# A change to a kernel

A Trainium2 kernel in raw Bass. Each change is traced through the code before it is run; then its result is given, and at the end why.

## The inputs

The reference program's inputs, by name, type and shape:

~~~text
x: float32 [50000, 128]
src: int32 [25000]
dst: int32 [25000]
edge_attr_64: float32 [25000, 64]
edge_weight: float32 [25000]
L0_gnn_W1: float32 [128, 128]
L0_gnn_b1: float32 [128]
L0_gnn_W2: float32 [128, 128]
L0_gnn_b2: float32 [128]
L1_gnn_Wqk: float32 [128, 128]
L1_gnn_bqk: float32 [128]
L1_gnn_Wv: float32 [128, 128]
L1_gnn_bv: float32 [128]
L1_gnn_Wo: float32 [128, 128]
L1_gnn_bo: float32 [128]
L1_gnn_gamma: float32 [128]
L1_gnn_beta: float32 [128]
L2_gnn_We1: float32 [320, 32]
L2_gnn_be1: float32 [32]
L2_gnn_We2: float32 [32, 128]
L2_gnn_be2: float32 [128]
L2_gnn_Wn1: float32 [256, 64]
L2_gnn_bn1: float32 [64]
L2_gnn_Wn2: float32 [64, 128]
L2_gnn_bn2: float32 [128]
L3_gnn_W: float32 [128, 128]
L3_gnn_b: float32 [128]
L3_gnn_gamma: float32 [128]
L3_gnn_beta: float32 [128]
~~~

## The kernel

This version passes the check below. Parts that the changes do not touch are left out, as marked.

~~~python
import math
from contextlib import ExitStack, contextmanager
import concourse.bass as bass
from concourse import mybir
F32 = mybir.dt.float32
BF16 = mybir.dt.bfloat16
F16 = mybir.dt.float16
I32 = mybir.dt.int32
ALU = mybir.AluOpType
ACT = mybir.ActivationFunctionType
AX_X = mybir.AxisListType.X
P = 128
D = 128
N = 50000
E = 25000
HEDGES = 10000
G = 4
NT = 200
# ... lines 19 to 21 left out
NHI, LO_BITS, NLO = 98, 9, 512
NN = NHI * NLO
# ... lines 24 to 30 left out
ZERO = 3200
XC = 2560
# ... lines 33 to 39 stand in the diff
K_LAST = K_EDGE + NT
# ... lines 41 to 49 left out
def pipeline(eng, n, parts, slots=2):
# ... lines 51 to 71 left out
def bounded(eng, count, *parts):
    with eng.Fori(0, count - 1, 2) as i:
        for part in parts:
            part(i, 0)
            part(i + 1, 1)
def bounded_from(eng, first, count, *parts):
    with eng.Fori(first, count - 1, 2) as i:
        for part in parts:
            part(i, 0)
            part(i + 1, 1)
# ... lines 82 to 114 left out
def build(nc, t, debug):
    root = ExitStack()
    with root:
# ... lines 118 to 123 stand in the diff
        sum_d = dram("sum_d", (NGE * P, G * P))
        src_d = dram("src_d", (EP,))
# ... lines 126 to 132 left out
        def sb(name, shape, dt=F32, ctx=root):
            return ctx.enter_context(nc.sbuf_tensor(f"{name}_{stage[0]}", shape, dt))
        def sem(name):
            return nc.alloc_semaphore(f"{name}_{stage[0]}")
# ... lines 137 to 141 left out
        K = sb("K", [P, K_COLS])
        ident = K[:, K_ID:K_ID + P]
        last_row = K[:, K_LAST:K_LAST + 1]
        edge_no = K[:, K_EDGE:K_EDGE + NT]
# ... lines 146 to 150 left out
        dstI = sb("dstI", [P, NT], I32)
# ... lines 152 to 155 left out
        ginv_dst = sb("ginv_dst", [P, NT])
        rg_dst = sb("rg_dst", [P, NT])
# ... lines 158 to 160 left out
        he_last = [sb("he_last0", [P, D]), sb("he_last1", [P, D])]
# ... lines 162 to 166 left out
        W = {n: sb("w_" + n, [P, D]) for n in
             ("W1", "W2", "Wvo", "We1a", "We1b", "We1c", "We2", "Wn1a", "Wn1b", "Wn2", "W3")}
        Wscore = sb("Wscore", [P, D + 1])
        urow = sb("urow", [1, 2 * TW])
        R = {n: sb("r_" + n, [P, D]) for n in ("b1", "b2", "bo", "bvo", "gamma", "beta", "bgamma", "bbeta", "b3")}
        C = {n: sb("c_" + n, [P, 1]) for n in ("be1", "be2", "bn1", "bqk", "bv")}
# ... lines 173 to 175 left out
        bank = [root.enter_context(nc.psum_tensor(f"bank{i}", [P, 512], F32)) for i in range(8)]
        passed = {n: sem("passed_" + n) for n in ("pool", "dve", "act", "pe", "sp")}
        def hold(name, eng, s, value):
            eng.wait_ge(s, value)
            eng.sem_inc(passed[name], 1)
        def rows_of(table, g, width, first=0):
# ... lines 182 to 222 left out
        def gather(pool, out, table, index, s):
            pool.indirect_dma_start(out=out, out_offset=None, in_=table,
                                    in_offset=bass.IndirectOffsetOnAxis(ap=index, axis=0)).then_inc(s, 16)
        def groups_of_low(eng):
            return eng.value_load(low_groups[0:1, 0:1], min_val=4, max_val=NGE)
        def steps_behind(eng):
            return eng.value_load(low_groups[0:1, 1:2], min_val=2, max_val=NH - 20)
        def pre_count(g, s, dmas):
            return (g - s) * (8 * dmas) + 16 * dmas
        with phase() as c:
# ... lines 233 to 235 left out
            rows = sb("rows", [NT // 2, 3, 2, P], I32, c)
            rowsF = sb("rowsF", [NT // 2, 4, 2, P], F32, c)
            wq, wv, wo, wqT, wvT = (sb(f"ld_{n}", [P, D], F32, c) for n in ("q", "v", "o", "qT", "vT"))
            tmpF, nextF = (sb(n, [P, NT], F32, c) for n in ("tmpF", "nextF"))
# ... lines 240 to 242 left out
            before = sb("before", [NT // 2, 2], I32, c)
# ... lines 244 to 248 left out
            deg = {n: sb("deg_" + n, [NHI, NLO], F32, c) for n in ("s", "h", "d")}
            a = {n: sb("a_" + n, [NHI, NLO], F32, c) for n in ("x", "y", "w", "root")}
# ... lines 251 to 258 stand in the diff
            mask = combine = sb("mask", [P, 2, G, G * P], F32, c)
# ... lines 260 to 271 left out
            add = sb("add", [P, 2, G, D], F32, c)
            junk = sb("junk", [P, G * P], F32, c)
            later = sb("later", [P, 3, G], F32, c)
# ... lines 275 to 286 stand in the diff
                    "loads", "zeroed", "zero_ready", "vec", "columns_ps", "columns_in", "weights_ps", "act_link", "rows_out",
                    "x_copied", "hot_ready", "lows_ready", "hot_used", "deg_ready", "root_ready", "totals_ready", "offsets_ps",
                    "meta_ready", "meta_out", "groups_ready", "cols_ready", "cols_ps", "set_up", "firsts_ready"))
            ms_in = [sem(f"ms_in{s}") for s in range(2)]
            q = [{n: sem(f"c{conv}_{n}") for n in (
# ... lines 292 to 295 left out
            er_in, bc_in, sums_out, sums_back, bcd_in, bcs_in = (
                [[sem(f"c{conv}_{n}{s}") for s in range(2)] for conv in range(2)]
                for n in ("er_in", "bc_in", "sums_out", "sums_back", "bcd_in", "bcs_in"))
            group_sums, he_bank, comb_bank, side = [bank[3], bank[4]], [bank[3], bank[4]], [bank[5], bank[6]], bank[7]
# ... lines 300 to 309 left out
            plan = [(wq[:, :], t["L1_gnn_Wqk"]), (wv[:, :], t["L1_gnn_Wv"]), (wo[:, :], t["L1_gnn_Wo"]),
# ... lines 311 to 321 left out
            plan += [(R[dst][:, :], t[n].partition_broadcast(P)) for dst, n in
                     (("b1", "L0_gnn_b1"), ("b2", "L0_gnn_b2"), ("bo", "L1_gnn_bo"), ("gamma", "L1_gnn_gamma"),
# ... lines 324 to 331 stand in the diff
            with nc.Block() as block:
                @block.sync
                def _(sp):
                    for dst, src in first_plan:
                        sp.dma_start(dst, src, allow_slow_non_contiguous=True).then_inc(first_loads, 16)
                    sp.dma_start(K0[:, :], t["consts"][:, K_COLS:K_COLS + Z_COLS]).then_inc(k0_in, 16)
                    for dst, src in plan[10:20]:
                        sp.dma_start(dst, src, allow_slow_non_contiguous=True).then_inc(loads, 16)
# ... lines 340 to 342 left out
                    for dst, src in plan[20:]:
                        sp.dma_start(dst, src, allow_slow_non_contiguous=True).then_inc(loads, 16)
                    sp.wait_ge(groups_ready, 1)
                    n = groups_of_low(sp)
                    sp.wait_ge(set_up, 1)
# ... lines 348 to 352 left out
                    def stages(conv):
# ... lines 354 to 365 left out
                        def load_back(g, s):
# ... lines 367 to 373 left out
                            sp.dma_start(bcs[:, s, :], src_d[bass.ds(g * (G * P), G * P)].partition_broadcast(P)).then_inc(
# ... lines 375 to 386 stand in the diff
                            store_sums(i - 2, 0)
# ... lines 388 to 391 left out
                        store_sums(n - 2, 0)
# ... lines 393 to 409 stand in the diff
                    nc.gpsimd.memset(base[:, :], math.e)
                    nc.gpsimd.memset(eps[:, :], EPS).then_inc(zero_ready, 1)
                    nc.gpsimd.memset(high_rows[:, :, :], 1.0).then_inc(zero_ready, 1)
                    nc.gpsimd.memset(carry[:, :, :, :], 0.0).then_inc(zero_ready, 1)
                    nc.gpsimd.memset(meta[:, :, :], 0.0).then_inc(zero_ready, 1)
                    pool.wait_ge(src_ready, 1)
                    def gathering(conv):
                        e = q[conv]
                        def gathers(g, s):
                            pool.wait_ge(e["h_ready"], g + 1)
                            nc.gpsimd.tensor_copy(ix[:, s, :], srcI[:, bass.ds(g * G, G)]).then_inc(e["ix_ready"], 1)
                            hold("pool", pool, e["ix_ready"], g + 1)
# ... lines 422 to 430 stand in the diff
                    pool.wait_ge(groups_ready, 1)
                    n = groups_of_low(pool)
                    pool.wait_ge(set_up, 1)
# ... lines 434 to 459 left out
                def _(pe):
                    pe.wait_ge(first_loads, 16 * len(first_plan))
# ... lines 462 to 466 left out
                    last.then_inc(columns_ps, 1)
# ... lines 468 to 486 stand in the diff
                    def sources(ready, b, of_low=False):
                        pe.wait_ge(hot_ready, ready)
                        pe.wait_ge(lows_ready, ready)
                        for j in range(G):
                            last = nc.tensor.matmul(bank[0][0:NHI, :], hot[:, b, j, 0:NHI], lows[:, b, j, :], start=False, stop=False,
                                                    skip_group_check=True)
                            if of_low:
                                last = nc.tensor.matmul(bank[1][0:NHI, :], hot[:, b, j, NHI:], lows[:, b, j, :], start=False,
                                                        stop=False, skip_group_check=True)
                        last.then_inc(hot_used, 1)
                    def destinations(ready, b):
                        pe.wait_ge(col_ready, ready)
                        for j in range(G):
                            last = nc.tensor.matmul(bank[2][0:NHI, :], hot[:, b, j, 0:NHI], lows[:, b, j, :], start=False, stop=False,
                                                    skip_group_check=True)
                        last.then_inc(col_used, 1)
                    def stages(conv):
# ... lines 504 to 507 left out
                        def sums(g, s):
# ... lines 509 to 516 left out
                            last.then_inc(e["sums_ps"], 1)
# ... lines 518 to 525 stand in the diff
                        if conv == 0:
                            bounded(pe, n, sums)
                        else:
# ... lines 529 to 534 stand in the diff
                            nc.tensor.matmul(side[:, D:D + 1], edge_cols[:, 1, :], ones[:, 0:1], start=True, stop=True)
                        nc.tensor.matmul(side[:, 0:D], edgesT[:, :, :].rearrange("p b r -> p (b r)"), weight[conv][:, :], start=True,
# ... lines 537 to 551 left out
                        def combined(g, s):
                            pe.wait_ge(e["he_ready"], g + 2)
                            pe.wait_ge(e["combine_ready"], g + 3)
                            pe.wait_ge(e["add_ready"], g + 1)
# ... lines 556 to 558 left out
                                                            he[:, s, k, :], start=k == 0, stop=k == j)
# ... lines 560 to 592 stand in the diff
                                last = nc.tensor.matmul(side[:, 256:256 + D],
# ... lines 594 to 600 stand in the diff
                    stages(0)
                    stages(1)
                @block.scalar
                def _(act):
                    act.preload_act_table(ACT.Sqrt)
                    act.sem_inc(q[0]["h_ready"], 2)
                    act.sem_inc(lows_ready, 3)
# ... lines 608 to 627 stand in the diff
                            last = nc.scalar.activation(lows[:, b, j, :], iota[:, :], ACT.Sign,
                                                        bias=split["ls"][:, bass.ds(at * G + j, 1)])
                        last.then_inc(lows_ready, 1)
                    def stages(conv):
# ... lines 632 to 636 left out
                        act.sem_inc(e["add_ready"], 2)
                        def relus(g, s):
                            if conv == 0:
                                signs(g * 2, 4, g, 5)
                                act.wait_ge(e["mixed"], g + 1)
                                nc.scalar.activation(root[:, s, :], tmp[:, s, 2, :], ACT.Sqrt, bias=eps[:, :],
                                                     scale=1.0 / D).then_inc(e["rooted"], 1)
                            act.wait_ge(e["scaled"], g + 1)
                            act.wait_ge(e["sums_ps"], g + 1)
                            if conv == 0:
                                for j in range(G):
                                    last = nc.scalar.activation(h[:, s, j, :], er[:, s, j, :], ACT.Relu, bias=nb[:, s, j:j + 1],
                                                                scale=rs[:, s, j:j + 1])
# ... lines 650 to 654 left out
                        def sums(g, s):
                            act.wait_ge(e["sums_ps"], g + 3)
                            hold("act", act, sums_out[conv][s], (g - s) * 8 + 16)
                            nc.scalar.activation(edgesT[:, 0, bass.ds(g, 1)], group_sums[s][:, 0:1], ACT.Copy)
# ... lines 659 to 664 stand in the diff
                            for j in range(G):
                                last = nc.scalar.activation(he[:, s, j, :], he_bank[j // 2][:, (j % 2) * TW:(j % 2) * TW + D], ACT.Copy,
                                                            scale=binv[:, s, j:j + 1])
                            last.then_inc(e["he_ready"], 1)
                        def additions(g, s):
                            act.wait_ge(e["comb_ps"], g + 3)
                            hold("act", act, e["landed"], g + 1)
                            if conv == 0:
                                last = nc.scalar.activation(add[:, s, :, :], comb_bank[s][:, :].rearrange("p (j f) -> p j f", j=G),
                                                            ACT.Copy)
                            else:
                                for j in range(G):
                                    last = nc.scalar.activation(add[:, s, j, :], comb_bank[s][:, j * P:(j + 1) * P], ACT.Copy,
# ... lines 678 to 684 stand in the diff
                                signed(g, s, 0)
                            additions(g, s)
# ... lines 687 to 700 stand in the diff
                def _(dve):
                    count = [0]
                    def link(ins):
                        count[0] += 1
                        ins.then_inc(vec, 1)
                        dve.wait_ge(vec, count[0])
# ... lines 707 to 714 left out
                    dve.sem_inc(col_ready, 3)
                    dve.wait_ge(first_loads, 16 * len(first_plan))
                    nc.vector.tensor_copy(rowsF[:, 0:3, :, :], rows[:, :, :, :]).then_inc(columns_in, 1)
                    dve.wait_ge(columns_ps, 1)
                    nc.vector.tensor_copy(srcI[:, :], columns[0]).then_inc(src_ready, 1)
# ... lines 720 to 741 left out
                    def halves(whole, hi, lo):
                        link(nc.vector.tensor_single_scalar(tmpI[:, :], whole[:, :], LO_BITS, ALU.arith_shift_right))
                        link(nc.vector.tensor_copy(split[hi][:, 0:NT], tmpI[:, :]))
                        link(nc.vector.tensor_single_scalar(tmpI[:, :], whole[:, :], NLO - 1, ALU.bitwise_and))
                        link(nc.vector.tensor_copy(split[lo][:, 0:NT], tmpI[:, :]))
# ... lines 747 to 751 left out
                    link(nc.vector.tensor_scalar(cnt[:, :], cnt[:, :], -5.0, float(NH), ALU.mult, ALU.add))
# ... lines 753 to 766 stand in the diff
                        link(nc.vector.tensor_copy(out_row[:, :], nextF[:, :]))
                        link(nc.vector.tensor_scalar(tmpF[:, :], dstF[:, 1:NT + 1], float(N), None, ALU.is_lt))
# ... lines 769 to 773 left out
                    def sources(k, b, at, free, of_low=False):
                        dve.wait_ge(hot_used, k + free)
                        for j in range(G):
                            for part, hi in enumerate(("hs", "hl") if of_low else ("hs",)):
                                last = nc.vector.tensor_scalar(hot[:, b, j, part * NHI:(part + 1) * NHI], iota[:, 0:NHI],
                                                               split[hi][:, bass.ds(at * G + j, 1)], None, ALU.is_equal)
                        last.then_inc(hot_ready, 1)
                    def destinations(k, b, free):
                        dve.wait_ge(col_used, k + free)
                        for j in range(G):
                            at = bass.ds(k * G + j, 1)
# ... lines 785 to 809 stand in the diff
                        dve.wait_ge(root_ready, 1)
                        link(nc.vector.reciprocal(a["root"][:, :], a["root"][:, :]))
                        link(nc.vector.tensor_tensor(a["w"][:, :], a["w"][:, :], a["root"][:, :], ALU.mult))
# ... lines 813 to 825 stand in the diff
                        link(nc.vector.tensor_copy(deg["d"][:, :], bank[2][0:NHI, :]))
                        link(nc.vector.memset(a["y"][:, :], 1.0))
                        link(nc.vector.tensor_tensor_scan(z, a["y"][:, :], deg["d"][:, :], 0.0, ALU.mult, ALU.add))
                        nc.vector.tensor_copy(totals[:, :], z[:, NLO - 1:NLO]).then_inc(totals_ready, 1)
# ... lines 830 to 838 left out
                        link(nc.vector.tensor_scalar(a["x"][:, :], node[:, :], float(N), None, ALU.is_lt))
                        link(nc.vector.tensor_scalar(a["y"][:, :], a["y"][:, :], -1.0, 1.0, ALU.mult, ALU.add))
# ... lines 841 to 847 stand in the diff
                    def stages(conv):
# ... lines 849 to 869 left out
                        def scales(g, s):
                            dve.wait_ge(e["rooted"], g + 1)
                            nc.vector.reciprocal(rs[:, s, :], root[:, s, :]).then_inc(e["inverted"], 1)
                            dve.wait_ge(e["inverted"], g + 1)
# ... lines 874 to 889 stand in the diff
# ... lines 890 to 907 left out
                            if conv == 0:
# ... lines 909 to 925 stand in the diff
# ... lines 926 to 929 left out
                            if conv == 0:
# ... lines 931 to 940 left out
                                nc.vector.tensor_tensor(later[:, 2, :], dump[:, :], now, ALU.subtract).then_inc(e["later_link"], 1)
# ... lines 942 to 958 left out
                        def inverted(g, s):
                            dve.wait_ge(e["he_ps"], g + 3)
                            for b in range(2):
                                last = nc.vector.tensor_tensor(
                                    binv[:, s, 2 * b:2 * b + 2], he_bank[b][:, D:D + TW + 1:TW],
                                    counts[:, bass.ds(g * G + 2 * b, 2)], ALU.add)
                            last.then_inc(e["count_link"], 1)
                            dve.wait_ge(e["count_link"], g + 1)
                            nc.vector.reciprocal(binv[:, s, :], binv[:, s, :]).then_inc(e["binv_ready"], 1)
# ... lines 968 to 977 stand in the diff
                                addressed(g - 1, 1 - s)
                            counted(g, s)
                            inverted(g, s)
# ... lines 981 to 983 left out
# ... lines 984 to 1008 stand in the diff
# ... lines 1009 to 1013 left out
        S = 4
# ... lines 1015 to 1618 left out
        with phase() as c:
# ... lines 1620 to 1622 left out
            B = 2 * G
# ... lines 1624 to 1968 left out
~~~

## The check

Each version is built for the chip and then run in the instruction-level simulator with its race detector on. The run must end, and the outputs must be finite and agree with the reference within bounds. A version can fail by a data race, a semaphore race, a deadlock, NaN or inf, wrong values, a read of memory that it has not written, or a refusal by the build. The simulator fills memory that was never written with NaN and refuses most reads of bytes that still belong to an earlier tile.

## Change 1, to the kernel above

~~~diff
--- before.py
+++ after.py
@@ -33,7 +33,7 @@
 TW = 132
 RW = 260
 EPS = 1e-5
-M_ONE, M_INDEX, M_GINV, M_Q, M_BARE, M_ROOT, M_DINV, M_CHIGH = range(8)
+M_ONE, M_INDEX, M_GINV, M_Q, M_BARE, M_ROOT = range(6)
 V_SUM, V_COUNT = 2 * D, 2 * D + 1
 K_ID = 0
 K_EDGE = K_ID + P
@@ -118,6 +118,7 @@
         def dram(name, shape):
             return nc.dram_tensor(name, shape, F32, kind="ExternalOutput" if debug else "Internal").ap()
         meta_d = dram("meta_d", (NN, 8))
+        dc_d = dram("dc_d", (NN, 2))
         sum1_d = dram("sum1_d", (ZERO * (NGE + 12), D))
         x1_d = dram("x1_d", (2 * XC * (NGE + 6), D))
         n_d = dram("n_d", (NN, XW))
@@ -251,8 +252,8 @@
             a["z"] = sb("a_z", [NHI, NLO + 1], F32, c)
             totals = sb("totals", [NHI, 1], F32, c)
             meta = sb("meta", [NHI, NLO, 8], F32, c)
-            low = sb("low", [P, NT], F32, c)
-            last_low = sb("last_low", [P, NT], F32, c)
+            low = ginv_dst
+            last_low = rg_dst
             bc, bcd, bcs = (sb(n, [P, 2, G * P], F32, c) for n in ("bc", "bcd", "bcs"))
             ix = sb("ix", [P, 2, G], I32, c)
             er, h = (sb(n, [P, 2, G, D], F32, c) for n in ("er", "h"))
@@ -275,12 +276,13 @@
             to = sb("to", [P, 2, G], I32, c)
             to_all = sb("to_all", [P, NT], I32, c)
             dump = sb("dump", [P, G], F32, c)
-            ms = sb("ms", [P, 2, G, 8], F32, c)
+            ms = sb("ms", [P, 2, G, 2], F32, c)
+            dc = sb("dc", [NHI, NLO, 2], F32, c)
             dinv = sb("dinv", [P, NT], F32, c)
             last_cols = sb("last_cols", [P, 2 * G], F32, c)
             weight = [W["W1"], W["W2"]]
-            first_loads, k0_in, src_ready, col_ready, col_used = (sem(n) for n in (
-                "first_loads", "k0_in", "src_ready", "col_ready", "col_used"))
+            first_loads, k0_in, src_ready, col_ready, col_used, low_in, dc_ready, dc_out = (sem(n) for n in (
+                "first_loads", "k0_in", "src_ready", "col_ready", "col_used", "low_in", "dc_ready", "dc_out"))
             loads, zeroed, zero_ready, vec, columns_ps, columns_in, weights_ps, act_link, rows_out, x_copied, \
                 hot_ready, lows_ready, hot_used, deg_ready, root_ready, totals_ready, offsets_ps, meta_ready, meta_out, \
                 groups_ready, cols_ready, cols_ps, set_up, firsts_ready = (sem(n) for n in (
@@ -324,8 +326,10 @@
                       ("beta", "L1_gnn_beta"), ("bgamma", "L3_gnn_gamma"), ("bbeta", "L3_gnn_beta"), ("b3", "L3_gnn_b"))]
             def pieces(ap, rows=4):
                 return ap.rearrange("(a b c) f -> b a (c f)", a=2, c=rows)
-            def clear(eng, first, count, rows=4):
-                eng.dma_start(pieces(sum1_d[bass.ds(first, count), :], rows), pieces(t["x"][N:N + count, :], rows)).then_inc(zeroed, 16)
+            def clear(eng, first, count, rows=5):
+                zeros = meta[0:80, 0:rows * (D // 8), :].rearrange("p l m -> p (l m)")
+                eng.dma_start(sum1_d[bass.ds(first, count), :].rearrange("(p b c) f -> p b (c f)", p=80, c=rows),
+                              zeros.unsqueeze(1).to_broadcast([80, count // (80 * rows), rows * D])).then_inc(zeroed, 16)
             def copy_x(eng, to_first, from_first, count):
                 eng.dma_start(pieces(x1_d[bass.ds(to_first, count), :]), pieces(t["x"][bass.ds(from_first, count), :])).then_inc(
                     x_copied, 16)
@@ -375,12 +379,13 @@
                                 bcs_in[conv][s], 16)
                         def behind(i, b):
                             if conv == 0:
-                                clear(sp, n * ZERO + (i * (ZERO // 5) + 6 * ZERO), ZERO // 5)
+                                clear(sp, n * ZERO + (i * (ZERO // 5) + 6 * ZERO), ZERO // 5, 4)
                             else:
                                 copy_x(sp, n * (2 * XC) + i * (2 * XC // 5), ((n * 5 + i) % NH) * (2 * XC // 5), 2 * XC // 5)
                         load_bc(0, 0)
                         load_bc(1, 1)
                         if conv == 0:
+                            clear(sp, 4 * ZERO, ZERO)
                             clear(sp, 5 * ZERO, ZERO)
                         with sp.Fori(2, n - 1, 2) as i:
                             load_bc(i, 0)
@@ -393,17 +398,22 @@
                         store_sums(n - 1, 1)
                         bounded(sp, m, behind)
                         bounded_from(sp, 2, n, load_back)
-                        sp.wait_ge(meta_ready, conv + 1)
-                        sp.dma_start(meta_d.rearrange("(p l) m -> p (l m)", p=NHI),
-                                     meta[:, :, :].rearrange("p l m -> p (l m)")).then_inc(meta_out, 16)
-                        if conv == 0:
+                        if conv == 1:
+                            sp.wait_ge(meta_ready, 1)
+                            sp.dma_start(meta_d.rearrange("(p l) m -> p (l m)", p=NHI),
+                                         meta[:, :, :].rearrange("p l m -> p (l m)")).then_inc(meta_out, 16)
+                        else:
+                            sp.wait_ge(dc_ready, 1)
+                            sp.dma_start(dc_d.rearrange("(p l) m -> p (l m)", p=NHI),
+                                         dc[:, :, :].rearrange("p l m -> p (l m)")).then_inc(dc_out, 16)
                             sp.wait_ge(firsts_ready, 1)
                             sp.dma_start(first_d.rearrange("(a r p) -> r a p", a=2, p=P), firsts[:, :, :]).then_inc(rows_out, 16)
                     stages(0)
                     stages(1)
                     hold("sp", sp, zeroed, n * 16 + m * 16 + 96)
                     hold("sp", sp, x_copied, n * 16 + m * 16)
-                    sp.wait_ge(meta_out, 32)
+                    sp.wait_ge(meta_out, 16)
+                    sp.wait_ge(dc_out, 16)
                     sp.wait_ge(rows_out, 48)
                 @block.gpsimd
                 def _(pool):
@@ -422,9 +432,9 @@
                             for j in range(G):
                                 gather(pool, er[:, s, j, :], t["x"] if conv == 0 else sum1_d[0:NN + G * P, :], ix[:, s, j:j + 1], er_in[conv][s])
                             if conv == 1:
-                                pool.wait_ge(meta_out, 16)
+                                pool.wait_ge(dc_out, 16)
                                 for j in range(G):
-                                    gather(pool, ms[:, s, j, :], meta_d, ix[:, s, j:j + 1], ms_in[s])
+                                    gather(pool, ms[:, s, j, :], dc_d, ix[:, s, j:j + 1], ms_in[s])
                         return gathers
                     gathering(0)(0, 0)
                     gathering(0)(1, 1)
@@ -468,19 +478,21 @@
                     pe.wait_ge(cols_ready, 1)
                     nc.tensor.matmul(side[:, 300:301], ones, cnt[:, :], start=True, stop=True)
                     nc.tensor.matmul(side[:, 301:302], edge_cols[:, 0, :], ones[:, 0:1], start=True, stop=True).then_inc(cols_ps, 1)
-                    pe.wait_ge(loads, 16 * len(plan))
-                    nc.tensor.transpose(bank[4][:, 0:D], wq[:, :], ident)
-                    nc.tensor.transpose(bank[4][:, D:2 * D], wv[:, :], ident).then_inc(weights_ps, 1)
-                    pe.wait_ge(act_link, 1)
-                    nc.tensor.matmul(bank[5][:, 0:D], wqT[:, :], wqT[:, :], start=True, stop=True)
-                    nc.tensor.matmul(bank[5][:, D:D + 1], wqT[:, :], C["bqk"][:, :], start=True, stop=True)
-                    nc.tensor.matmul(bank[5][0:1, 256:256 + D], C["bqk"][:, :], wqT[:, :], start=True, stop=True)
-                    nc.tensor.matmul(bank[5][0:1, 256 + D:256 + D + 1], C["bqk"][:, :], C["bqk"][:, :], start=True, stop=True)
                     pe.wait_ge(groups_ready, 1)
-                    nc.tensor.matmul(bank[7][:, 0:D], wvT[:, :], wo[:, :], start=True, stop=True)
-                    nc.tensor.matmul(bank[7][:, D:2 * D], C["bv"][:, :].to_broadcast([P, P]), wo[:, :], start=True,
-                                     stop=True).then_inc(weights_ps, 1)
+                    def weight_products():
+                        nc.tensor.transpose(bank[5][:, 0:D], wq[:, :], ident)
+                        nc.tensor.transpose(bank[5][:, D:2 * D], wv[:, :], ident).then_inc(weights_ps, 1)
+                        pe.wait_ge(act_link, 1)
+                        nc.tensor.matmul(bank[6][:, 0:D], wqT[:, :], wqT[:, :], start=True, stop=True)
+                        nc.tensor.matmul(bank[6][:, D:D + 1], wqT[:, :], C["bqk"][:, :], start=True, stop=True)
+                        nc.tensor.matmul(bank[6][0:1, 256:256 + D], C["bqk"][:, :], wqT[:, :], start=True, stop=True)
+                        nc.tensor.matmul(bank[6][0:1, 256 + D:256 + D + 1], C["bqk"][:, :], C["bqk"][:, :], start=True, stop=True)
+                        nc.tensor.matmul(bank[5][:, 0:D], wvT[:, :], wo[:, :], start=True, stop=True)
+                        nc.tensor.matmul(bank[5][:, D:2 * D], C["bv"][:, :].to_broadcast([P, P]), wo[:, :], start=True,
+                                         stop=True).then_inc(weights_ps, 1)
                     n = groups_of_low(pe)
+                    pe.wait_ge(set_up, 1)
+                    m = steps_behind(pe)
                     pe.sem_inc(hot_used, 6)
                     pe.wait_ge(set_up, 1)
                     pe.sem_inc(col_used, 6)
@@ -518,8 +530,8 @@
                             if conv == 0:
                                 sources(g * 2 + 5, 5)
                         def counted_before(g, s):
-                            for k in range(3):
-                                destinations(g * 3 + (k + 1), 3 - s * 3 + k)
+                            for k in range(2):
+                                destinations(g * 2 + (k + 2), 4 - s * 2 + k)
                         def counted_and_sums(g, s):
                             counted_before(g, s)
                             sums(g, s)
@@ -529,6 +541,8 @@
                             sums(0, 0)
                             counted_and_sums(1, 1)
                             bounded_from(pe, 2, n, counted_and_sums)
+                        if conv == 0:
+                            pe.wait_ge(loads, 16 * len(plan))
                         pe.wait_ge(e["sums_in"], n + 2)
                         if conv == 0:
                             pe.wait_ge(cols_ready, 2)
@@ -560,33 +574,30 @@
                             last.then_inc(e["comb_ps"], 1)
                         def counted_first(g, s):
                             if conv == 0:
-                                sources(n * 2 + (g * 3 + 1), 3 - s * 3)
+                                sources(n * 2 + m + (g * 3 + 1), 3 - s * 3)
                             else:
-                                destinations(n * 3 + (g * 2 + 2), 2 - s * 2)
+                                destinations(n * 2 + (g * 3 + 1), 3 - s * 3)
                         def counted_rest(g, s):
-                            if conv == 0:
-                                sources(n * 2 + (g * 3 + 2), 4 - s * 3)
-                                sources(n * 2 + (g * 3 + 3), 5 - s * 3)
-                            else:
-                                destinations(n * 3 + (g * 2 + 3), 3 - s * 2)
+                            for k in range(1, 3):
+                                if conv == 0:
+                                    sources(n * 2 + m + (g * 3 + (k + 1)), 3 - s * 3 + k)
+                                else:
+                                    destinations(n * 2 + (g * 3 + (k + 1)), 3 - s * 3 + k)
                         def slot(g, s):
                             hyperedges(g, s)
                             counted_first(g, s)
                             combined(g, s)
                             counted_rest(g, s)
                         hyperedges(0, 0)
+                        if conv == 0:
+                            bounded(pe, m, lambda i, b: sources(n * 2 + (i + 4), b + 4))
                         combined(0, 0)
                         slot(1, 1)
                         bounded_from(pe, 2, n, slot)
                         counted_first(n, 0)
                         counted_rest(n, 0)
-                        m = steps_behind(pe)
-                        def behind(i, b):
-                            if conv == 0:
-                                sources(n * 5 + (i + 4), b)
-                            else:
-                                destinations(n * 5 + (i + 4), b)
-                        bounded(pe, m, behind)
+                        if conv == 1:
+                            bounded(pe, m, lambda i, b: destinations(n * 5 + (i + 4), b))
                         pe.wait_ge(e["last_cols_ready"], 1)
                         for s in range(2):
                             for k in range(G):
@@ -594,7 +605,10 @@
                                                         last_cols[:, s * G + k:s * G + k + 1].to_broadcast([P, P]), he[:, s, k, :],
                                                         start=s + k == 0, stop=s + k == G)
                         last.then_inc(e["last_ps"], 1)
-                        if conv == 1:
+                        if conv == 0:
+                            pe.wait_ge(e["add_ready"], n + 2)
+                            weight_products()
+                        else:
                             pe.wait_ge(totals_ready, 1)
                             nc.tensor.matmul(bank[0][0:NHI, 0:1], K0[0:NHI, Z_AFTER:Z_AFTER + NHI], totals[:, :], start=True,
                                              stop=True).then_inc(offsets_ps, 1)
@@ -608,20 +622,13 @@
                     for dst, src in plan[0:10]:
                         act.dma_start(dst, src, allow_slow_non_contiguous=True).then_inc(loads, 16)
                     act.wait_ge(first_loads, 16 * len(first_plan))
-                    for k in range(5):
-                        clear(act, k * ZERO, ZERO, 8)
-                    act.wait_ge(weights_ps, 1)
-                    nc.scalar.activation(wqT[:, :], bank[4][:, 0:D], ACT.Copy)
-                    nc.scalar.activation(wvT[:, :], bank[4][:, D:2 * D], ACT.Copy).then_inc(act_link, 1)
-                    act.wait_ge(weights_ps, 2)
-                    nc.scalar.activation(Wscore[:, :], bank[5][:, 0:D + 1], ACT.Copy)
-                    for j in range(2):
-                        nc.scalar.activation(urow[:, j * TW:j * TW + D + 1], bank[5][0:1, 256:256 + D + 1], ACT.Copy)
-                    nc.scalar.activation(W["Wvo"][:, :], bank[7][:, 0:D], ACT.Copy).then_inc(act_link, 1)
-                    act.wait_ge(zero_ready, 1)
+                    act.wait_ge(zero_ready, 4)
+                    for k in range(4):
+                        clear(act, k * ZERO, ZERO)
                     act.wait_ge(groups_ready, 1)
                     n = groups_of_low(act)
                     act.wait_ge(set_up, 1)
+                    m = steps_behind(act)
                     def signs(k, b, at, free):
                         hold("act", act, hot_used, k + free)
                         for j in range(G):
@@ -659,6 +666,8 @@
                             nc.scalar.activation(edgesT[:, 1, bass.ds(g, 1)], group_sums[s][:, G * P - 1:G * P], ACT.Copy)
                             nc.scalar.activation(sumT[:, s, :], group_sums[s][:, :], ACT.Copy).then_inc(e["sums_in"], 1)
                         lagged(act, n, relus, sums)
+                        if conv == 0:
+                            bounded(act, m, lambda i, b: signs(n * 2 + i, b + 4, n * 2 + i, 5))
                         def rows_of_edges(g, s):
                             act.wait_ge(e["binv_ready"], g + 1)
                             act.wait_ge(e["comb_ps"], g + 1)
@@ -678,7 +687,7 @@
                                                                 scale=dinv[:, bass.ds(g * G + j, 1)])
                             last.then_inc(e["add_ready"], 1)
                         def signed(g, s, k):
-                            signs(n * 2 + (g * 3 + k), s * 3 + k, n * 2 + (g * 3 + k), 1)
+                            signs(n * 2 + m + (g * 3 + k), s * 3 + k, n * 2 + m + (g * 3 + k), 1)
                         def slot(g, s):
                             rows_of_edges(g, s)
                             if conv == 0:
@@ -687,14 +696,26 @@
                             if conv == 0:
                                 signed(g, s, 1)
                                 signed(g, s, 2)
-                        bounded(act, n, slot)
+                        rows_of_edges(0, 0)
+                        additions(0, 0)
                         if conv == 0:
-                            m = steps_behind(act)
-                            def behind(i, b):
-                                signs(n * 5 + i, b, n * 5 + i, 5)
-                            bounded(act, m, behind)
+                            for k in range(3):
+                                signed(0, 0, k)
+                        slot(1, 1)
+                        bounded_from(act, 2, n, slot)
+                        if conv == 0:
+                            hold("act", act, hot_used, n * 5 + m + 6)
+                            nc.scalar.activation(a["y"][:, :], bank[1][0:NHI, :], ACT.Copy, scale=0.5).then_inc(low_in, 1)
                             act.wait_ge(deg_ready, 1)
                             nc.scalar.activation(a["root"][:, :], a["w"][:, :], ACT.Sqrt).then_inc(root_ready, 1)
+                            act.wait_ge(weights_ps, 1)
+                            nc.scalar.activation(wqT[:, :], bank[5][:, 0:D], ACT.Copy)
+                            nc.scalar.activation(wvT[:, :], bank[5][:, D:2 * D], ACT.Copy).then_inc(act_link, 1)
+                            act.wait_ge(weights_ps, 2)
+                            nc.scalar.activation(Wscore[:, :], bank[6][:, 0:D + 1], ACT.Copy)
+                            for j in range(2):
+                                nc.scalar.activation(urow[:, j * TW:j * TW + D + 1], bank[6][0:1, 256:256 + D + 1], ACT.Copy)
+                            nc.scalar.activation(W["Wvo"][:, :], bank[5][:, 0:D], ACT.Copy)
                     stages(0)
                     stages(1)
                 @block.vector
@@ -753,14 +774,15 @@
                     link(nc.vector.tensor_scalar(cnt[:, :], cnt[:, :], 2.0, None, ALU.max))
                     link(nc.vector.tensor_copy(low_groups[:, 1:2], cnt[:, :]))
                     dve.sem_inc(set_up, 1)
+                    m = steps_behind(dve)
                     def ends():
-                        link(nc.vector.tensor_scalar(tmpF[:, :], edge_no, float(NN), None, ALU.add))
-                        link(nc.vector.tensor_copy(dump[:, :], tmpF[:, 0:G]))
-                        halves(dstI, "hd", "ld")
                         link(nc.vector.tensor_tensor(seg_end[:, :], dstF[:, 1:NT + 1], nextF[:, :], ALU.not_equal))
                         link(nc.vector.tensor_scalar(last_low[:, :], dstF[:, 1:NT + 1], float(HEDGES - 1), None, ALU.is_equal))
                         link(nc.vector.tensor_tensor(last_low[:, :], last_low[:, :], seg_end[:, :], ALU.mult))
                     def places():
+                        halves(dstI, "hd", "ld")
+                        dve.wait_ge(weights_ps, 2)
+                        link(nc.vector.tensor_tensor(R["bvo"][:, :], bank[5][:, D:2 * D], R["bo"][:, :], ALU.add))
                         link(nc.vector.tensor_tensor(nextF[:, :], dstF[:, 1:NT + 1], tmpF[:, :], ALU.subtract))
                         link(nc.vector.tensor_tensor(nextF[:, :], nextF[:, :], seg_end[:, :], ALU.mult))
                         link(nc.vector.tensor_tensor(nextF[:, :], nextF[:, :], tmpF[:, :], ALU.add))
@@ -785,25 +807,25 @@
                             nc.vector.tensor_scalar(hot[:, b, j, 0:NHI], iota[:, 0:NHI], split["hd"][:, at], None, ALU.is_equal)
                             last = nc.vector.tensor_scalar(lows[:, b, j, :], iota[:, :], split["ld"][:, at], None, ALU.is_equal)
                         last.then_inc(col_ready, 1)
-                    def of_sources(m):
+                    def of_sources():
                         dve.wait_ge(hot_used, n * 5 + m + 6)
-                        for k, name in ((0, "s"), (1, "h")):
-                            link(nc.vector.tensor_copy(a["z"][:, 1:NLO + 1], bank[k][0:NHI, :]))
-                            link(nc.vector.tensor_scalar(a["z"][:, 0:1], a["z"][:, NLO:NLO + 1], -1.0, None, ALU.mult))
-                            link(nc.vector.tensor_tensor(deg[name][:, :], a["z"][:, 1:NLO + 1], a["z"][:, 0:NLO], ALU.subtract))
-                            link(nc.vector.tensor_scalar(deg[name][:, :], deg[name][:, :], 0.5, None, ALU.mult))
-                            if k == 1:
-                                link(nc.vector.tensor_tensor(deg["h"][:, :], deg["s"][:, :], deg["h"][:, :], ALU.subtract))
-                            else:
-                                nc.vector.tensor_scalar(a["w"][:, :], deg["s"][:, :], 1.0, None, ALU.add).then_inc(deg_ready, 1)
+                        link(nc.vector.tensor_scalar(a["z"][:, 1:NLO + 1], bank[0][0:NHI, :], 0.5, None, ALU.mult))
+                        link(nc.vector.tensor_scalar(a["z"][:, 0:1], a["z"][:, NLO:NLO + 1], -1.0, None, ALU.mult))
+                        link(nc.vector.tensor_tensor(deg["s"][:, :], a["z"][:, 1:NLO + 1], a["z"][:, 0:NLO], ALU.subtract))
+                        dve.wait_ge(low_in, 1)
+                        nc.vector.tensor_tensor(deg["h"][:, 0:1], a["y"][:, 0:1], a["y"][:, NLO - 1:NLO], ALU.add)
+                        link(nc.vector.tensor_tensor(deg["h"][:, 1:NLO], a["y"][:, 1:NLO], a["y"][:, 0:NLO - 1], ALU.subtract))
+                        link(nc.vector.tensor_tensor(deg["h"][:, :], deg["s"][:, :], deg["h"][:, :], ALU.subtract))
                         link(nc.vector.tensor_scalar(a["x"][:, :], deg["s"][:, :], 1.0, None, ALU.max))
                         link(nc.vector.reciprocal(a["x"][:, :], a["x"][:, :]))
                         link(nc.vector.tensor_scalar(a["y"][:, :], deg["s"][:, :], 1.0, None, ALU.min))
                         link(nc.vector.tensor_tensor(a["x"][:, :], a["x"][:, :], a["y"][:, :], ALU.mult))
+                        link(nc.vector.tensor_copy(dc[:, :, 0], a["x"][:, :]))
+                        nc.vector.tensor_tensor(dc[:, :, 1], a["x"][:, :], deg["h"][:, :], ALU.mult).then_inc(dc_ready, 1)
+                        nc.vector.tensor_scalar(a["w"][:, :], deg["s"][:, :], 1.0, None, ALU.add).then_inc(deg_ready, 1)
+                    def of_sources_behind():
                         dve.wait_ge(zero_ready, 4)
-                        link(nc.vector.tensor_copy(meta[:, :, M_DINV], a["x"][:, :]))
-                        nc.vector.tensor_tensor(meta[:, :, M_CHIGH], a["x"][:, :], deg["h"][:, :], ALU.mult).then_inc(meta_ready, 1)
-                    def of_sources_behind():
+                        dve.wait_ge(deg_ready, 1)
                         link(nc.vector.tensor_tensor(high_rows[0:NHI, :, :].rearrange("q j p -> q p j"),
                                                      a["x"][:, :].rearrange("q (p j) -> q p j", j=G),
                                                      deg["h"][:, :].rearrange("q (p j) -> q p j", j=G), ALU.mult))
@@ -813,13 +835,12 @@
                         link(nc.vector.tensor_tensor(a["w"][:, :], a["w"][:, :], a["root"][:, :], ALU.mult))
                         link(nc.vector.tensor_scalar(a["w"][:, :], a["w"][:, :], -0.5, 1.5, ALU.mult, ALU.add))
                         link(nc.vector.tensor_tensor(a["w"][:, :], a["w"][:, :], a["root"][:, :], ALU.mult))
-                        dve.wait_ge(meta_out, 16)
                         link(nc.vector.memset(meta[:, :, M_ONE], 1.0))
                         link(nc.vector.tensor_copy(meta[:, :, M_GINV], a["w"][:, :]))
                         link(nc.vector.scalar_tensor_tensor(out=meta[:, :, M_ROOT], in0=deg["s"][:, :], scalar=1.0, in1=a["w"][:, :],
                                                             op0=ALU.add, op1=ALU.mult))
                         link(nc.vector.tensor_tensor(a["w"][:, :], a["w"][:, :], a["w"][:, :], ALU.mult))
-                    def of_destinations(m):
+                    def of_destinations():
                         node = a["x"]
                         z = a["z"][:, 0:NLO]
                         dve.wait_ge(col_used, n * 5 + m + 6)
@@ -841,7 +862,7 @@
                         link(nc.vector.tensor_tensor(a["x"][:, :], a["x"][:, :], a["y"][:, :], ALU.mult))
                         link(nc.vector.tensor_copy(meta[:, :, M_BARE], a["x"][:, :]))
                         nc.vector.tensor_tensor(meta[:, :, M_Q], a["w"][:, :], a["x"][:, :], ALU.mult).then_inc(meta_ready, 1)
-                        dve.wait_ge(meta_ready, 2)
+                        dve.wait_ge(meta_ready, 1)
                         for k, (one, other) in enumerate(((M_Q, M_Q), (M_Q, M_BARE), (M_Q, M_BARE), (M_BARE, M_BARE))):
                             link(nc.vector.scalar_tensor_tensor(out=a["y"][:, :], in0=meta[:, :, one], scalar=1.0, in1=meta[:, :, other],
                                                                 op0=ALU.mult, op1=ALU.mult, accum_out=node_sums[:, k:k + 1]))
@@ -874,16 +895,16 @@
                             nc.vector.tensor_tensor(nb[:, s, :], neg[:, s, :], rs[:, s, :], ALU.mult).then_inc(e["scaled"], 1)
                         def first_sums(g, s):
                             dve.wait_ge(ms_in[s], pre_count(g, s, G))
-                            nc.vector.tensor_copy(dinv[:, bass.ds(g * G, G)], ms[:, s, :, M_DINV])
+                            nc.vector.tensor_copy(dinv[:, bass.ds(g * G, G)], ms[:, s, :, 0])
                             for j in range(G):
                                 last = nc.vector.scalar_tensor_tensor(
-                                    out=er[:, s, j, :], in0=er[:, s, j, :], scalar=ms[:, s, j, M_DINV:M_DINV + 1],
+                                    out=er[:, s, j, :], in0=er[:, s, j, :], scalar=ms[:, s, j, 0:1],
                                     in1=R["b1"][:, :], op0=ALU.mult, op1=ALU.add)
                             last.then_inc(e["row_link"], 1)
                             dve.wait_ge(e["row_link"], g + 1)
                             for j in range(G):
                                 last = nc.vector.scalar_tensor_tensor(
-                                    out=er[:, s, j, :], in0=he_last[0][:, :], scalar=ms[:, s, j, M_CHIGH:M_CHIGH + 1],
+                                    out=er[:, s, j, :], in0=he_last[0][:, :], scalar=ms[:, s, j, 1:2],
                                     in1=er[:, s, j, :], op0=ALU.mult, op1=ALU.add)
                             last.then_inc(e["scaled"], 1)
                         def masks(g, s):
@@ -909,17 +930,16 @@
                                 dve.wait_ge(e["mask_ready"], g + 3)
                                 nc.vector.tensor_copy(counts[:, bass.ds(g * G, G)], in_group[:, s, :]).then_inc(e["counted"], 1)
                             else:
-                                for k in range(3):
-                                    destinations(g * 3 + k, s * 3 + k, 1)
+                                for k in range(2):
+                                    destinations(g * 2 + k, s * 2 + k + 2, 3)
                         bounded(dve, n, masks)
                         if conv == 0:
                             dve.wait_ge(e["counted"], n)
                             link(nc.vector.tensor_scalar(edge_cols[:, 1, 0:NGE], counts[:, 0:NT:G], first_row, None, ALU.mult))
                             link(nc.vector.tensor_scalar(edge_cols[:, 1, 64:64 + NGE], counts[:, G - 1:NT:G], last_row, None, ALU.mult))
-                            dve.wait_ge(act_link, 2)
-                            link(nc.vector.tensor_tensor(R["bvo"][:, :], side[:, D:2 * D], R["bo"][:, :], ALU.add))
                             dve.sem_inc(cols_ready, 1)
-                            ends()
+                            link(nc.vector.tensor_scalar(tmpF[:, :], edge_no, float(NN), None, ALU.add))
+                            link(nc.vector.tensor_copy(dump[:, :], tmpF[:, 0:G]))
                         def mixing(g, s):
                             dve.wait_ge(bcs_in[conv][s], pre_count(g, s, 1))
                             dve.wait_ge(e["comb_ps"], g + 1)
@@ -968,10 +988,10 @@
                         def counted(g, s):
                             if conv == 0:
                                 for k in range(3):
-                                    sources(n * 2 + (g * 3 + k), s * 3 + k, n * 2 + (g * 3 + k), 1)
+                                    sources(n * 2 + m + (g * 3 + k), s * 3 + k, n * 2 + m + (g * 3 + k), 1)
                             else:
-                                for k in range(2):
-                                    destinations(n * 3 + (g * 2 + k), s * 2 + k, 3)
+                                for k in range(3):
+                                    destinations(n * 2 + (g * 3 + k), s * 3 + k, 1)
                         def slot(g, s):
                             reached(g, s)
                             if conv == 0:
@@ -984,25 +1004,29 @@
                         width = D + 1 if conv == 0 else D
                         nc.vector.tensor_copy(across[:, 0:width], side[:, 0:width]).then_inc(e["across_in"], 1)
                         reached(0, 0)
-                        counted(0, 0)
-                        inverted(0, 0)
+                        if conv == 0:
+                            bounded(dve, m, lambda i, b: sources(n * 2 + i, b + 4, n * 2 + i, 5))
+                            counted(0, 0)
+                            inverted(0, 0)
+                        else:
+                            inverted(0, 0)
+                            counted(0, 0)
                         mixing(1, 1)
                         slot(1, 1)
                         bounded_from(dve, 2, n, lambda g, s: (mixing(g, s), slot(g, s)))
                         if conv == 0:
                             addressed(n - 1, 1)
-                        m = steps_behind(dve)
                         def behind(i, b):
-                            if conv == 0:
-                                sources(n * 5 + i, b, n * 5 + i, 5)
-                            else:
-                                destinations(n * 5 + i, b, 5)
-                        bounded(dve, m, behind)
+                            destinations(n * 5 + i, b, 5)
+                        if conv == 1:
+                            bounded(dve, m, behind)
+                        if conv == 0:
+                            ends()
                         nc.vector.tensor_copy(last_cols[:, :], last_low[:, bass.ds((n - 2) * G, 2 * G)]).then_inc(e["last_cols_ready"], 1)
                         if conv == 0:
-                            of_sources(m)
+                            of_sources()
                         else:
-                            of_destinations(m)
+                            of_destinations()
                         dve.wait_ge(e["last_ps"], 1)
                         nc.vector.tensor_copy(he_last[conv][:, :], side[:, 256:256 + D]).then_inc(e["last_in"], 1)
                         dve.wait_ge(e["last_in"], 1)
~~~

### Trace

1. The hunks, in diff order:
- M_DINV and M_CHIGH disappear. `dc_d` (NN, 2) is new in DRAM.
- `low` and `last_low` become `ginv_dst` and `rg_dst`. `ms` shrinks to 2 columns, `dc` is new, and so are semaphores low_in, dc_ready and dc_out.
- `clear` now reads zeros from `meta`. SP clears block 4, ACT clears blocks 0-3.
- SP stores `dc` in conv 0 and `meta` in conv 1. Pool gathers `ms` from `dc_d`.
- PE moves the weight products to the end of conv 0, into banks 5 and 6.
- Source "behind" steps move to slots 4 and 5, ahead of the slot loop. Conv 1 counts 2 then 3 destinations per group instead of 3 then 2.
- ACT reads bank 1 into `a["y"]` and copies the weights late.
- DVE: `ends`, `places`, `of_sources`, slot order and the bvo read change.

2. Shapes of `clear`. With rows=5, `zeros` is `meta[0:80, 0:80, :]`, 640 floats, equal to 5*128. 3200 = 80*8*5, so both sides are [80, 8, 640]. With rows=4, 640 = 80*2*4 and both sides are [80, 2, 512]. Partition 79 lies below NHI=98. The repeat is on the source, which the Trainium skill's DMA page permits; destination elements are named once. Legal.

3. Count of `zeroed`. ACT gives 4*16, SP gives 16+16 for blocks 4 and 5, and the loops give n*16+m*16. The total is n*16+m*16+96, as in the final hold. Closed.

4. Is `meta` zero before it is read? Pool's four increments of zero_ready end with the `meta` memset, and ACT has `act.wait_ge(zero_ready, 4)`. SP prints no such wait; it has `sp.wait_ge(groups_ready, 1)` and `sp.wait_ge(set_up, 1)`, both from setup. Whether that setup depends on Pool is decided in lines left out (348-352, 707-741). SP reaches the clear only after first loads, matmuls and a long chain of DVE links. Open as a risk.

5. Is `meta` overwritten while clears still read it? `of_sources_behind` writes M_ONE and M_GINV, and the meta_out wait is gone. Conv 1 gathers of `sum1_d` need finished clears, and DVE consumes them through `er_in`. The call site and Pool's wait on zeroed are left out. Nothing printed shows the overlap.

6. Source slots, conv 0. Initial credits are hot_used 6 and lows_ready 3, so item k is ready at k+4.
- First stage: items 2g and 2g+1 sit in slots 4 and 5.
- Behind: item 2n+i, slot b+4, PE waits 2n+i+4. `free`=5 means items through k-2 are finished, which is the distance-2 reuse.
- Slot loop, base B=2n+m: g=0 uses slots 0,1,2 and g=1 uses 3,4,5. Item B+4 in slot 4 waits for B+5, that is B-1 finished items, covering B-2, the last user of slot 4. Item B+5 likewise covers B-1.
- PE at g=1 waits B+4 on slot 0, and at (n,0) waits B+3n+1 on slot 3, item B+3(n-1). The total is 5n+m. Correct.

7. Destination slots, conv 1. Item 2g+k is in slot 2s+k+2; PE at g waits 2g+k+2 on slot 4-2s+k, which is item 2(g-1)+k. `free`=3 covers distance 4.
- Second stage, base 2n: slot 2 at item 2n+2 needs items through 2n-4, its last user. Slot 3 needs 2n-3, slot 4 needs 2n-2, slot 5 needs 2n-1. All are exactly covered.
- Slots 0 and 1 were released when DVE waited hot_used n*5+m+6.
- Behind begins at 5n with `free`=5; slot 0 was last used by item 5n-6. Correct.
- The call consuming the last first-stage pair is left out; it uses the changed helper.

8. Deadlock at the new order. PE runs hyperedges(0,0), then m source steps, then combined(0,0). DVE runs reached, the m steps, counted, then inverted. Item B+2 needs B-3 finished, which PE supplies before combined. ACT supplies m signs, then rows_of_edges after binv_ready, then additions after combined, then the signs of g=0, which PE wants only in slot(1,1). No cycle.

9. End of conv 0. DVE sets last_cols_ready, then waits hot_used and low_in. ACT holds the same hot_used, copies bank 1 and increments low_in. DVE increments deg_ready, and ACT takes the root. PE issues last_ps, waits add_ready n+2 (credit 2 plus n additions), then transposes into bank 5. ACT increments act_link, PE finishes and weights_ps reaches 2. No cycle, and banks 5 and 6 are drained first.

10. Arithmetic in `of_sources`. Column 0 was 0.5*(z1+zNLO), now y[0]+y[NLO-1] with y halved. The others are differences of neighbours, and deg["h"] stays s minus that. `dc` holds x and x*h, the old M_DINV and M_CHIGH. The unlinked column-0 write precedes a linked instruction on the same strict-FIFO engine, and that completion is waited on.

11. `dc` path: dc_ready, SP store, dc_out 16, Pool wait, gather of 2 columns, `ms[..., 0]` and `ms[..., 1:2]`. Final meta_out 16 matches one store. Closed.

12. Bank 5 at weights_ps 2. DVE reads `bank[5][:, D:2 * D]` in `places` after `dve.wait_ge(weights_ps, 2)`, while ACT reads `bank[5][:, 0:D]` for Wvo after the same wait. The old `act_link, 2` wait is gone. The Trainium skill's PSUM page says two engines reading one bank and quadrant together collide. ACT first does Wscore and two urow copies, so when DVE is already waiting its short read comes first. Both are reads; the call site of `places` is left out. Risk on the chip, with no conflicting write: conv 1's write of bank 5 follows ACT's he_ready and DVE's combine_ready.

13. Moved `ends`. `dump`, used in the loop through `later`, is computed before it. `last_low` is written before `last_cols` reads it. `halves(dstI...)` uses tmpI, so tmpF survives until `places`. R["bo"] is loaded by then, since PE waited `loads`. The `ginv_dst` and `rg_dst` aliases have later users in lines left out.

14. SBUF: +4096 for dc, -192 for ms, -1600 for two tiles, net +2304 bytes; no total can be formed.

15. Weighing. Every counter and slot closes exactly. The open points are SP's read of `meta` without a printed zero_ready wait, the clears' reads before `meta` is rewritten, and the shared read of bank 5; none is certain. The riskiest new access with a printed closing line is ACT's clear from `meta`, closed by `act.wait_ge(zero_ready, 4)`. The forecast is a pass, with a data race the main alternative.

Verdict before the run: it passes the check (chance of passing: 57 in 100).

### Result

The version failed with a data race.

~~~text
RaceCondition: Single-core race (core 0)
READ(meta_1) without proper synchronization with prior op WRITE(meta_1) which is Pool instruction #9, but this READ is only synchronized with Pool instructions through #4. The current op is SDMA packets on HWDGE queue of SP (qSPDynamicHW) engines 0,1,2,3,4,5,6,7,8,9,10,11,12,13,14,15 (#31 on engine 0).
Prior Instruction I-535 :  PL Memset out=[dt.float32@meta_1_set:[[4096, 98], [1, 4096]]] mode=Const constant=0  update:S[zero_ready_1]++1
Current Instruction I-110 :  SP DMACopy out=[dt.float32@sum1_d_set+2457600:[[640, 640], [1, 1], [1, 640]]] in=[dt.float32@meta_1_set:[[4096, 80], [0, 8], [1, 640]]] queue=qSPDynamicHW mode=Copy oob_is_err=True cce_op=AluOpType.bypass single_packet=False ant_dge_precooked=False  update:S[zeroed_1]+=16
  Fil
~~~

## Trying a fix

Step 4 found this fault. SP's clear, I-110, reads `meta_1` for row 19200 (2457600/128, block 6) while synchronized with Pool only through #4; the memset I-535 is Pool #9. The wait belongs beside SP's `set_up` wait, before every SP clear, likely including one inside `load_bc`.

~~~diff
--- before.py
+++ after.py
@@ -350,4 +350,5 @@
                     n = groups_of_low(sp)
                     sp.wait_ge(set_up, 1)
+                    sp.wait_ge(zero_ready, 4)
                     m = steps_behind(sp)
                     for s in range(2):
~~~

Pool's `meta` memset is the fourth increment of `zero_ready`, and Pool waits for nothing before it, so SP's wait orders the memset ahead of its clears and adds no cycle. No count or space changes. The remaining risk is step 5's: `of_sources_behind` rewrites `meta` with no printed wait on `zeroed`, so a write race with late clears could now show. A pass is moderately likely. Chance of passing: 66 in 100.

The patched version failed with a data race.

~~~text
PsumBankConflict: PSUM bank conflict (core 0): Activation READ(bank5) and the earlier DVE READ(bank5) both use PSUM bank 5, partitions 0-31, and nothing orders them: the earlier instruction is DVE instruction #667 and engine Activation is only synchronized with DVE instructions through #661. Two engines may not access one 2048-byte PSUM bank within the same 32-partition quadrant at the same time, reads included and whether or not their bytes overlap (here partitions 0-127 on DVE and 0-127 on Activation): the bank is one single-ported RAM per partition and the hardware does not arbitrate. On trn2 the NEFF runs to completion and NRT reports TRAINIUM_NC_ERROR_TYPE_PSUM_COLLISION (NRT_EXEC_COMPLETED_WITH_ERR, code 1004), a colliding read can return corrupted data and a colliding Activation or DVE write is mostly dropped; measured for every pairing of a PE write, an Activation read or write and a DVE read or write in one block, clean across quadrants and across banks. Order the two with a semaphore wait, or put them on different banks. (neuron-cc's scheduler fences such pairs, in a pass c
~~~

### A second try, on top of the first

The `meta_1` race is gone, and the bank conflict that it hid now shows, the one that step 12 left as a risk. The message pairs an earlier DVE read of bank5, DVE #667, with an Activation read of bank5; Activation is synchronized with DVE only through #661. Its end is cut. After `weights_ps` 2, DVE reads `bank[5][:, D:2 * D]` in `places`, and ACT, still busy with `Wscore` and `urow`, reads `bank[5][:, 0:D]` for `Wvo`, likely the named read. The change set this off by dropping the increment after `Wvo` and DVE's `act_link` 2 wait. The repair can order the two reads. Restoring that pair does so: the increment is attached to ACT's last read of bank 5. The reverse order would hold ACT for `places`, whose call site is left out.

~~~diff
--- before.py
+++ after.py
@@ -717,5 +717,5 @@
                             for j in range(2):
                                 nc.scalar.activation(urow[:, j * TW:j * TW + D + 1], bank[6][0:1, 256:256 + D + 1], ACT.Copy)
-                            nc.scalar.activation(W["Wvo"][:, :], bank[5][:, 0:D], ACT.Copy)
+                            nc.scalar.activation(W["Wvo"][:, :], bank[5][:, 0:D], ACT.Copy).then_inc(act_link, 1)
                     stages(0)
                     stages(1)
@@ -783,5 +783,5 @@
                     def places():
                         halves(dstI, "hd", "ld")
-                        dve.wait_ge(weights_ps, 2)
+                        dve.wait_ge(act_link, 2)
                         link(nc.vector.tensor_tensor(R["bvo"][:, :], bank[5][:, D:2 * D], R["bo"][:, :], ALU.add))
                         link(nc.vector.tensor_tensor(nextF[:, :], dstF[:, 1:NT + 1], tmpF[:, :], ALU.subtract))
~~~

`act_link` reaches 2 only after ACT's `Wvo` read, which itself follows `weights_ps` 2, so DVE still sees PE's product and no longer shares bank 5. PE waits only for `act_link` 1, and ACT needs nothing from `places` to reach the second increment, so no cycle forms. Conv 1's PE write stays behind DVE's `combine_ready`. A hidden race on `meta` or in the left-out users of the aliased tiles remains possible; a pass is likelier. Chance of passing: 73 in 100.

The patched version passed the check.

The pass confirms the two waits together; the patched version was not run on a chip. Both cure, and the `clear` from `meta` stays. They give up SP's freedom to clear before the memset and DVE's to read bank 5 beside ACT. A wait before `load_bc(0, 0)` is another printed place. That the reported clear stands in `load_bc` was a guess at left-out lines. That the two reads are those for `Wvo` and `R["bvo"]` was inferred from printed lines, since the message quotes neither instruction and the call site of `places` is left out. "ACT's last read of bank 5" holds for conv 0 only: conv 1's `additions` reads `comb_bank[s]`, and `comb_bank` is `[bank[5], bank[6]]`.

## Why change 1 failed

A DMA read of SBUF that another engine wrote needs a wait that reaches its writer's completion. The Trainium skill's architecture page says engines synchronize only through semaphores, so a chip could copy stale bytes into `sum1_d`. Before the change `clear` read rows of `t["x"]`, an input in DRAM, and needed no such wait.

The second rule is the one that step 12 named and the second message repeats: two engines may not access one bank and quadrant at once, reads included. Before the change `dve.wait_ge(act_link, 2)` kept DVE's read for `R["bvo"]` behind ACT's copy for `Wvo`. Both reads were of bank 7 then, since `side` is `bank[7]`, so they needed an order then too.

The trace in hindsight. Step 4 found the place but did not follow it. It wrote "SP prints no such wait", then leaned on a "long chain of DVE links" as if elapsed time were order, and step 15 demoted it to "none is certain".

The printed code pointed the other way. The printed increments on Pool's memsets are on `zero_ready`, and no printed line carries them into `groups_ready` or `set_up`, the waits that SP had. ACT had its own explicit `zero_ready, 4` before clearing. A missing edge should have outweighed a hoped-for one.

Step 12 is also unsound: "its short read comes first" is a timing guess, and "Both are reads" is no excuse under the rule that it had just named. The second run reported a conflict of two reads in bank 5. The patched version orders DVE's read behind ACT's last read of bank 5 in conv 0. Step 15 then weighed this as one more open point, although `weights_ps` 2 released both engines at once. The slot counts of steps 6 and 7 and the bytes of step 14 recount correctly.

To carry over. When a DMA's source moves from an input tensor to an SBUF buffer that another engine fills, check on every queue issuing that DMA for a wait reaching the fill's own completion. A wait given to one issuing engine does not cover another unless a semaphore carries that order on to it. When one wait releases two engines onto the same PSUM bank and quadrant, look for an order between them, even if both only read.
